# A change to a kernel

A Trainium2 kernel in raw Bass. Each change is traced through the code before it is run; then its result is given, and at the end why.

## The inputs

From the reference program:

~~~python
kernel_name = 'mk_adaln_ffn_d1_seqx_r2_412dc3'
~~~

The reference program's inputs, by name, type and shape:

~~~text
x: float32 [32, 128, 512]
itok_B_0_63: int32 [32]
L0_cond_W: float32 [64, 512, 512]
L0_cond_b: float32 [64, 512]
L0_ffn_w_gate: float32 [1536, 512]
L0_ffn_w_up: float32 [1536, 512]
L0_ffn_w_down: float32 [512, 1536]
~~~

## The kernel

This version passes the check below. Parts that the changes do not touch are left out, as marked.

~~~python
from contextlib import ExitStack
import concourse.bass as bass
from concourse import mybir
B, S, H = 32, 128, 512
CATS = 64
INNER = 1536
BLOCK = 32
P = 128
CHUNK = 512
CHUNKS = B * S // CHUNK
BPC = CHUNK // S
KH = H // P
NT = INNER // P
ROW = NT * CHUNK
PIECE_TILES = 3
PIECE = PIECE_TILES * CHUNK
Q = NT // PIECE_TILES
PIECES = Q * CHUNKS
WCOLS = INNER * H // P
WBLOCKS = WCOLS // BLOCK
TILE_BLOCKS = 512 // BLOCK
SLICES = 3
WSLICES = WCOLS // 512
BANKS = 6
FIRST_STEPS, LOOP_STEPS = 8, 6
HALF = 5
# ... lines 27 to 35 stand in the diff
ROUND = 1.5 * 2.0 ** 23
ROUND32 = ROUND * 32
RMAX = bass.bass_isa.ReduceOp.max
def adaln_ffn(nc, x, cats, cond_w, cond_b, w_gate, w_up, w_down, out):
    f32, f16, i16 = mybir.dt.float32, mybir.dt.float16, mybir.dt.int16
    i32, u16, bf16 = mybir.dt.int32, mybir.dt.uint16, mybir.dt.bfloat16
    ALU, ACT, AX = mybir.AluOpType, mybir.ActivationFunctionType, mybir.AxisListType
    gate_dram = nc.dram_tensor("gate_scratch", (PIECES, P, PIECE), f32, kind="Internal").ap()
    up_dram = nc.dram_tensor("up_scratch", (PIECES, P, PIECE), f32, kind="Internal").ap()
    gcode_dram = nc.dram_tensor("gate_code_scratch", (PIECES, P, PIECE), i16, kind="Internal").ap()
    ctx = ExitStack()
    with ctx:
        arena = ctx.enter_context(nc.sbuf_tensor("arena", [P, 207 * 1024], mybir.dt.uint8))
        base = nc.sbuf_base - 207 * 1024
        def place(name, offset, shape, dt):
            return nc.alloc_sbuf_tensor_at(name, [P] + shape, dt, offset=base + offset)
        K = 1024
        wt_gate = place("wt_gate", 0, [2, KH, INNER], f16)
        gate_ring = place("gate_ring", 0, [GSLOTS, PIECE], f32)
        cond_head = place("cond_head", 24 * K, [CHUNKS - 1, KH, CHUNK], f32)
        xq_head = place("xq_head", 24 * K, [CHUNKS - 1, 2, KH, CHUNK], f16)
        bias_rows = place("bias_rows", 80 * K, [H], f32)
        onehot = place("onehot", 82 * K, [B], f32)
        xcode = place("xcode", 84 * K, [KH * CHUNK], i16)
        wd_tile = place("wd_tile", 88 * K, [INNER], f32)
        mag = place("mag", 80 * K, [2, PIECE], i16)
        junk = place("junk", 86 * K, [PIECE], bf16)
        act_codes = place("act_codes", 0, [PIECES, PIECE], i16)
        wt_up = place("wt_up", 96 * K, [2, KH, INNER], f16)
        wt_down = place("wt_down", 120 * K, [2, NT, H], f16)
        w_ring = place("w_ring", 96 * K, [BPC, KH, H], f32)
        x_ring = place("x_ring", 128 * K, [BPC, H], f32)
        xt = place("xt", 136 * K, [2, KH, S], f32)
        R = 144 * K
        wf = place("wf", R, [WSLICES, 512], f32)
        ws = place("ws", R + 24 * K, [SLICES, 512], f32)
        wparts = place("wparts", R + 30 * K, [SLICES, 2, 512], f16)
        stage = place("stage", R + 36 * K, [2, PIECE_TILES, CHUNK], f32)
        code_ring = place("code_ring", R, [CSLOTS, PIECE], i16)
        sig = place("sig", R + 12 * K, [2, PIECE], f32)
        sigq = place("sigq", R + 24 * K, [2, PIECE], u16)
        sig_int = place("sig_int", R + 12 * K, [2, PIECE], i32)
        pcode = place("pcode", R + 24 * K, [2, PIECE], f32)
        cond_last = place("cond_last", R + 48 * K, [1, KH, CHUNK], f32)
# ... lines 80 to 89 stand in the diff
        ocode = place("ocode", R + 42 * K, [2, PIECE], i16)
        x_res = place("x_res", R + 48 * K, [2, H], f32)
        y_out = place("y_out", R + 52 * K, [2, H], f32)
        C = R + 56 * K
        wstep = place("wstep", C, [3, WBLOCKS], f32)
        wrecip = place("wrecip", C + 2304, [3, WBLOCKS], f32)
        ident32 = place("ident32", C + 4608, [P], f32)
        ident16 = place("ident16", C + 5120, [P], f16)
        bias = place("bias", C + 5376, [B, KH], f32)
        cat_f = place("cat_f", C + 5888, [B], f32)
        cat_row = place("cat_row", C + 6016, [B], i32)
        part_i = place("part_i", C + 6144, [1], i32)
        part_f = place("part_f", C + 6176, [1], f32)
        cond_max = place("cond_max", C + 6208, [CHUNKS + 1], f32)
        tile_max = place("tile_max", C + 6272, [2, PIECES + 1], f32)
        p_max = place("p_max", C + 6560, [2, FIRST_STEPS], f32)
        o_max = place("o_max", C + 6624, [2, USLOTS], f32)
        NS = 48
        scal = place("scal", C + 6688, [NS], f32)
        cat_id = place("cat_id", C + 6880, [B], i32)
        assert C + 7008 <= 207 * K
        def cond_chunk_at(i):
            last = isinstance(i, int) and i == CHUNKS - 1
            return cond_last[:, 0:1, :, :] if last else cond_head[:, bass.ds(i, 1), :, :]
        def xq_at(i, part):
            last = isinstance(i, int) and i == CHUNKS - 1
            return xq_last[:, 0:1, part, :, :] if last else xq_head[:, bass.ds(i, 1), part, :, :]
        def act_piece(n):
            return act_codes[:, bass.ds(n, 1), :].rearrange("p a n -> p (a n)")
        def up_slot(s):
            return up_head[:, s, :] if s < USLOTS - 2 else up_tail[:, s - USLOTS + 2, :]
        def gate_step(i, u):
            if isinstance(i, int) and i == 0:
# ... lines 123 to 130 stand in the diff
        def scalar_column():
            n = next(names)
            return scal[:, n:n + 1]
        psum = [ctx.enter_context(nc.psum_tensor(f"bank{n}", [P, CHUNK], f32)) for n in range(6)]
        wt_bank = ctx.enter_context(nc.psum_tensor("wt_bank", [P, 2, KH, P], f16))
        bias_bank = ctx.enter_context(nc.psum_tensor("bias_bank", [P, 512], f32))
        def sem(name):
            return ctx.enter_context(nc.semaphore(name))
        idx_in, bias_in, wgate_in, wup_in = sem("idx_in"), sem("bias_in"), sem("wgate_in"), sem("wup_in")
        w_in = [sem(f"w_in{n}") for n in range(BPC)]
        x_in = [sem(f"x_in{n}") for n in range(BPC)]
        consts, idents = sem("consts"), sem("idents")
        onehot_made, bias_summed, bias_ready = sem("onehot_made"), sem("bias_summed"), sem("bias_ready")
        x_turned, x_copied = sem("x_turned"), sem("x_copied")
        cond_done, cond_copied = sem("cond_done"), sem("cond_copied")
        w_scaled, w_rounded, w_stepped = sem("w_scaled"), sem("w_rounded"), sem("w_stepped")
        w_high, w_low, w_turned, wt_ready = sem("w_high"), sem("w_low"), sem("w_turned"), sem("wt_ready")
        wscale_ready = sem("wscale_ready")
        wblocks_maxed = sem("wblocks_maxed")
        wdown_tile_in, wdown_maxed = sem("wdown_tile_in"), sem("wdown_maxed")
        wdown_in = [sem(f"wdown_in{m}") for m in range(KH)]
        xcode_made, xhigh_made, xq_ready = sem("xcode_made"), sem("xhigh_made"), sem("xq_ready")
        tile_done, tile_copied, piece_maxed = sem("tile_done"), sem("tile_copied"), sem("piece_maxed")
        part_maxed = sem("part_maxed")
        stage_out = [sem(f"stage_out{n}") for n in range(2)]
# ... lines 156 to 162 stand in the diff
        umag_made, pmag_made, pmag_act, max_used = sem("umag_made"), sem("pmag_made"), sem("pmag_act"), sem("max_used")
        up_again_in = [sem(f"up_again_in{n}") for n in range(2)]
        ucode_made, prod_used = sem("ucode_made"), sem("prod_used")
        ocode_made, ohigh_made, o_ready = sem("ocode_made"), sem("ohigh_made"), sem("o_ready")
        xres_in = [sem(f"xres_in{n}") for n in range(2)]
        y_out_done = [sem(f"y_out_done{n}") for n in range(2)]
        out_done, y_made = sem("out_done"), sem("y_made")
        p_merged, o_merged = sem("p_merged"), sem("o_merged")
        part_max, all_max = sem("part_max"), sem("all_max")
        scalar_step, scale_ready = sem("scalar_step"), sem("scale_ready")
        pm = [scalar_column() for _ in range(8)]
        am = [scalar_column() for _ in range(8)]
        (WG, COND, WU, WD, GATE, ACTV, UP, PROD) = range(8)
        w_mul = [scalar_column() for _ in range(3)]
        w_div = [scalar_column() for _ in range(3)]
        s_x, k_x = scalar_column(), scalar_column()
        s_g, k_g, s_u, k_u = (scalar_column() for _ in range(4))
        c_p, s_p, k_p = (scalar_column() for _ in range(3))
        c_o, s_o, k_o, k_y = (scalar_column() for _ in range(4))
        tmp = [scalar_column() for _ in range(3)]
        R_X, R_GATE, R_ACT, R_UP, R_PROD = 1, 2, 3, 4, 5
        x_flat = x
# ... lines 185 to 190 left out
        def held(eng, value):
            if not isinstance(value, int):
                eng.compute_val(value)
            return value
        block = ctx.enter_context(nc.Block())
        @block.sync
        def _(sp):
            def load_x_batch(i, r, first):
                b = BPC * i + r
                if not first:
                    turned = held(sp, b - BPC + 1)
# ... lines 202 to 221 left out
            def load_chunk(i, gate_part):
                for r in range(BPC):
                    load_x_batch(i, r, False)
                    load_w_batch(i, r, False)
                    if gate_part is not None and r % 2 == 1:
                        at = SLICES * (gate_part + r // 2)
                        sp.dma_start(wf[:, at:at + SLICES, :], wg_view[:, at:at + SLICES, :]).then_inc(wgate_in, 16)
            load_chunk(1, 0)
            load_chunk(2, 2)
            with sp.Fori(3, CHUNKS) as i:
# ... lines 232 to 234 left out
            with sp.Fori(0, KH) as m:
# ... lines 236 to 240 left out
            for m in range(KH):
                sp.dma_start(wf_down[:, m, :], wd_view[:, m, :]).then_inc(wdown_in[m], 16)
            def load_gate(n, s):
                sp.dma_start(gate_ring[:, s, :], piece_rows(gate_dram, n)).then_inc(gate_in[s], 16)
            def gate_codes(i, last):
                for u in range(steps_of(i)):
                    n, s, _ = gate_step(i, u)
                    made = held(sp, n + 1)
                    sp.wait_ge(idx_in, 16)
                    sp.wait_ge(code_made, made)
                    sp.dma_start(piece_rows(gcode_dram, n), code_ring[:, s, :]).then_inc(gcode_out[s], 16)
                    if not last or u < LOOP_STEPS - GSLOTS:
                        load_gate(n + GSLOTS, s)
            sp.wait_ge(stage_out[0], 16 * PIECES // 2)
            sp.wait_ge(stage_out[1], 16 * PIECES // 2)
            sp.wait_ge(tile_done, NT * CHUNKS)
            for s in range(GSLOTS):
                load_gate(s, s)
            gate_codes(0, False)
            with sp.Fori(1, HALF - 1) as i:
                gate_codes(i, False)
# ... lines 262 to 271 stand in the diff
                    used = held(sp, PIECES + CSLOTS * turn + s - CSLOTS + 1)
                    sp.wait_ge(idx_in, 16)
                    sp.wait_ge(step_done, used)
                    load_codes(CSLOTS * turn + s, s)
            def load_up(n, s):
                sp.dma_start(up_slot(s), piece_rows(up_dram, n)).then_inc(up_in[s], 16)
            for n in range(2):
                sp.wait_ge(stage_out[n], 16 * (PIECES - 1))
            sp.wait_ge(tile_done, 2 * NT * CHUNKS)
            for s in range(USLOTS - 2):
                load_up(s, s)
            for n in range(2):
                sp.wait_ge(stage_out[n], 16 * PIECES)
            for s in range(USLOTS - 2, USLOTS):
                sp.wait_ge(umag_made, s - USLOTS + 3)
                load_up(s, s)
            with sp.Fori(1, (PIECES - 2) // USLOTS) as turn:
                for s in range(USLOTS):
                    used = held(sp, 2 + USLOTS * turn + s - USLOTS + 1)
                    sp.wait_ge(idx_in, 16)
                    sp.wait_ge(umag_made, used)
                    load_up(USLOTS * turn + s, s)
            def load_again(n, q):
                sp.dma_start(up_again[:, q % 2, :], piece_rows(up_dram, n)).then_inc(up_again_in[q % 2], 16)
            def load_x(b, r):
                sp.dma_start(x_res[:, r % 2, :], x_flat[bass.ds(b, 1), :, :].rearrange("a s d -> (a s) d"))\
                    .then_inc(xres_in[r % 2], 16)
# ... lines 299 to 304 stand in the diff
                load_again(q + 2, q)
            def finish_chunk(i, pairs_left, last):
                for r in range(BPC):
                    if r < pairs_left:
                        used = held(sp, Q * i + Q + r + 1)
                        sp.wait_ge(idx_in, 16)
                        sp.wait_ge(prod_used, used)
                        load_again(Q * i + Q + r + 2, r)
                    made = held(sp, BPC * i + r + 1)
                    sp.wait_ge(idx_in, 16)
                    sp.wait_ge(y_made, made)
                    sp.dma_start(out[bass.ds(BPC * i + r, 1), :, :].rearrange("a s h -> (a s) h"),
                                 y_out[:, r % 2, :]).then_inc(y_out_done[r % 2], 16)
                    if not last or r < 2:
                        load_x(BPC * i + r + 2, r)
            with sp.Fori(0, CHUNKS - 2) as i:
                finish_chunk(i, BPC, False)
            finish_chunk(CHUNKS - 2, 2, False)
            finish_chunk(CHUNKS - 1, 0, True)
            for r in range(2):
                sp.wait_ge(y_out_done[r], 16 * B // 2)
        @block.gpsimd
        def _(pool):
            nc.gpsimd.iota(part_i[:, :], pattern=[[0, 1]], base=0, channel_multiplier=1).then_inc(consts, 1)
            nc.gpsimd.memset(ident32[:, :], 0.0).then_inc(idents, 1)
            nc.gpsimd.memset(ident16[:, :], 0.0).then_inc(idents, 1)
            pool.wait_ge(idents, 2)
            for ident in (ident32, ident16):
                nc.gpsimd.affine_select(out=ident[:, :], in_=ident[:, :], compare_op=ALU.not_equal, fill=1.0,
                                        base=0, pattern=[[-1, P]], channel_multiplier=1).then_inc(idents, 1)
            def over_partitions(which):
                pool.wait_ge(part_max, which + 1)
                nc.gpsimd.partition_all_reduce(am[which], pm[which], P, RMAX).then_inc(all_max, 1)
            for which in (WG, COND, WU, WD, GATE):
                over_partitions(which)
            def codes(i):
                first = isinstance(i, int) and i == 0
                for u in range(steps_of(i)):
                    n, s, turn = gate_step(i, u)
                    loaded, stored = held(pool, 16 * turn + 16), held(pool, 16 * turn)
                    read = held(pool, n - GSLOTS + 1)
                    pool.wait_ge(scale_ready, R_GATE)
                    pool.wait_ge(gate_in[s], loaded)
                    if not first or u >= GSLOTS:
                        pool.wait_ge(gcode_out[s], stored)
# ... lines 350 to 364 stand in the diff
                codes(i)
            over_partitions(ACTV)
            with pool.Fori(0, PIECES // CSLOTS) as turn:
                for s in range(CSLOTS):
                    loaded, used = held(pool, 16 * turn + 16), held(pool, PIECES + CSLOTS * turn + s - 1)
                    made = held(pool, PIECES + CSLOTS * turn + s + 1)
                    if s < CSLOTS - 1:
                        pool.wait_ge(scale_ready, R_ACT)
                        pool.wait_ge(gcode_in[s], loaded)
                        pool.wait_ge(step_done, used)
                        nc.gpsimd.tensor_scalar(pcode[:, s % 2, :], code_ring[:, s, :], k_p, 0.0,
                                                ALU.mult, ALU.add).then_inc(pcode_pool, 1)
                    pool.wait_ge(scale_ready, R_ACT)
                    pool.wait_ge(sig_made, made)
                    nc.gpsimd.tensor_scalar(sig_int[:, s % 2, :], sig[:, s % 2, :], 65536.0, 0.0,
                                            ALU.mult, ALU.add).then_inc(sig_scaled, 1)
            over_partitions(UP)
            over_partitions(PROD)
        @block.scalar
        def _(act):
            act.dma_start(cat_row[0:CATS, :], cats.rearrange("(a n) -> a n", a=1).to_broadcast([CATS, B]))\
# ... lines 386 to 394 left out
            def high_part(w, it, j, first):
# ... lines 396 to 399 left out
                nc.scalar.activation(wparts[:, j, 0, :], ws[:, j, :], ACT.Copy, scale=w_mul[w])\
                    .then_inc(w_high, 1)
            def copy_wt(w, it, j):
                n = WSLICES * w + SLICES * it + j
                act.wait_ge(w_turned, n + 1)
                if w < 2:
                    dst = (wt_gate, wt_up)[w][:, :, :, bass.ds((SLICES * it + j) * P, P)]
                else:
                    dst = wt_down[:, :, 4 * j:4 * j + 4, bass.ds(it * P, P)]
                nc.scalar.activation(dst, wt_bank[:, :, :, :], ACT.Copy).then_inc(wt_ready, 1)
# ... lines 410 to 419 left out
            with act.Fori(1, 4) as i:
# ... lines 421 to 423 left out
            with act.Fori(5, CHUNKS) as i:
                cond_chunk(i, False, True)
            def copy_tile(i, n, first, dram, side):
                q, t = n // PIECE_TILES, NT * i + n
                done = 16 * (Q // 2) * i + 16 * (q // 2)
                if n % PIECE_TILES == 0 and (not first or q >= 2):
                    act.wait_ge(stage_out[q % 2], done)
                    act.wait_ge(piece_maxed, Q * i + q - 1)
                act.wait_ge(tile_done, t + 1)
                nc.scalar.activation(stage[:, q % 2, n % PIECE_TILES, :], psum[n % BANKS][:, :], ACT.Copy)\
                    .then_inc(tile_copied, 1)
                if n % PIECE_TILES == PIECE_TILES - 1:
                    act.wait_ge(tile_copied, t + 1)
                    act.dma_start(piece_rows(dram, Q * i + q - side * PIECES),
                                  stage[:, q % 2, :, :].rearrange("p t c -> p (t c)")).then_inc(stage_out[q % 2], 16)
# ... lines 439 to 450 left out
                        if n % 4 == 1:
                            high_part(w, it, n // 4, False)
                        if n % 4 == 3:
                            copy_wt(w, it, n // 4)
                if late:
                    copy_wt(w, it, SLICES - 1)
            gate_chunk(0, True, 1, True)
            with act.Fori(1, 4) as i:
                gate_chunk(i, False, 1, False)
            gate_chunk(4, False, 2, True)
            with act.Fori(5, CHUNKS) as i:
                gate_chunk(i, False, 2, False)
            def sigmoid(i, u):
                n, s, _ = gate_step(i, u)
                act.wait_ge(code_made, n + 1)
                if not (isinstance(i, int) and i == 0 and u < 2):
                    act.wait_ge(step_done, n - 1)
                nc.scalar.activation(sig[:, u % 2, :], code_ring[:, s, :], ACT.Sigmoid, scale=s_g)\
                    .then_inc(sig_made, 1)
                nc.scalar.activation(mag[:, u % 2, :], code_ring[:, s, :], ACT.Abs).then_inc(mag_made, 1)
            def up_chunk(i):
# ... lines 472 to 478 stand in the diff
                        u += 1
            up_chunk(0)
            with act.Fori(1, HALF) as i:
                up_chunk(i)
            n = 0
            for c, count in enumerate(ACT_STEPS):
                for t in range(NT):
                    copy_tile(CHUNKS + HALF + c, t, False, up_dram, 1)
                    if t < count:
                        act.wait_ge(gcode_in[n % CSLOTS], 16 * (n // CSLOTS) + 16)
                        act.wait_ge(step_done, PIECES + n - 1)
                        nc.scalar.activation(sig[:, n % 2, :], code_ring[:, n % CSLOTS, :], ACT.Sigmoid, scale=s_g)\
                            .then_inc(sig_made, 1)
                        if n % CSLOTS == CSLOTS - 1:
                            act.wait_ge(scale_ready, R_ACT)
# ... lines 494 to 516 stand in the diff
                    if not first or q >= 2:
                        act.wait_ge(prod_used, Q * i + q - 1)
                    nc.scalar.activation(ucode[:, q % 2, :], up_again[:, q % 2, :], ACT.Copy, scale=k_u)\
                        .then_inc(ucode_made, 1)
            act.wait_ge(umag_made, PIECES)
            up_codes(0, True)
            with act.Fori(1, CHUNKS) as i:
                up_codes(i, False)
        @block.tensor
        def _(pe):
            pe.wait_ge(idents, 4)
            def turn_x(i, r, first):
                b = BPC * i + r
                pe.wait_ge(x_in[r], 16 * i + 16)
                if not first or r >= 2:
                    pe.wait_ge(x_copied, b - 1)
                for k in range(KH):
                    mm = nc.tensor.transpose(psum[4 + r % 2][:, k * S:(k + 1) * S],
                                             x_ring[:, r, k * P:(k + 1) * P], ident32[:, :])
                mm.then_inc(x_turned, 1)
            def cond_matmul(i, r, first):
                b = BPC * i + r
# ... lines 539 to 556 left out
            def cond_chunk(i, first, last, weights):
                for r in range(BPC):
                    if r < BPC - 1:
                        turn_x(i, r + 1, first)
                    elif not last:
                        turn_x(i + 1, 0, False)
                    cond_matmul(i, r, first)
                    if weights and r >= 1:
                        turn_w(0, i - 4, r - 1, isinstance(i, int) and i == 4 and r == 1)
# ... lines 566 to 572 left out
            with pe.Fori(1, 4) as i:
                cond_chunk(i, False, False, False)
            cond_chunk(4, False, False, True)
            with pe.Fori(5, CHUNKS - 1) as i:
# ... lines 577 to 592 left out
            def gate_chunk(i, w, late):
                it = i if w == 1 else i - 4
                first = isinstance(i, int) and i == 0
# ... lines 596 to 605 left out
            with pe.Fori(1, 4) as i:
                gate_chunk(i, 1, False)
            gate_chunk(4, 2, True)
            with pe.Fori(5, CHUNKS - 1) as i:
                gate_chunk(i, 2, False)
            gate_chunk(CHUNKS - 1, 2, False)
            with pe.Fori(0, CHUNKS - 1) as i:
# ... lines 613 to 621 left out
            def down_chunk(i, h):
                for r in range(BPC):
                    pe.wait_ge(y_made, BPC * i + r - BPC + 1)
                    for k in range(NT):
                        if r == 0 and k % PIECE_TILES == 0:
                            pe.wait_ge(o_ready, Q * i + k // PIECE_TILES + 1)
# ... lines 628 to 638 left out
            with pe.Fori(1, CHUNKS // 2) as pair:
# ... lines 640 to 642 left out
        def _(dve):
            steps = [0]
            def link(ins):
                steps[0] += 1
                ins.then_inc(scalar_step, 1)
                dve.wait_ge(scalar_step, steps[0])
            V = nc.vector
            dve.wait_ge(consts, 1)
            link(V.tensor_copy(part_f[:, :], part_i[:, :]))
            dve.wait_ge(bias_in, 32)
            link(V.tensor_copy(cat_f[0:CATS, :], cat_row[0:CATS, :]))
            V.tensor_scalar(onehot[0:CATS, :], cat_f[0:CATS, :], part_f[0:CATS, 0:1], None,
                            ALU.is_equal).then_inc(onehot_made, 1)
            def weight_steps(w, which):
                link(V.tensor_scalar(wstep[:, w, :], wstep[:, w, :], 1.0 / W_QMAX, TINY, ALU.mult, ALU.max))
                link(V.reciprocal(wrecip[:, w, :], wstep[:, w, :]))
                V.tensor_reduce(pm[which], wstep[:, w, :], AX.X, ALU.max).then_inc(part_max, 1)
            def weight_scale(w, which):
                dve.wait_ge(all_max, which + 1)
                mul_i, div_i, e_i = (a.bitcast(i32) for a in (w_mul[w], w_div[w], tmp[1]))
                link(V.tensor_scalar(tmp[0], am[which], W_QMAX, None, ALU.mult))
                link(V.tensor_scalar(e_i, tmp[0].bitcast(i32), 23, None, ALU.logical_shift_right))
                link(V.tensor_scalar(tmp[2].bitcast(i32), e_i, -1.0, 268.0, ALU.mult, ALU.add))
                link(V.tensor_scalar(mul_i, tmp[2].bitcast(i32), 23, None, ALU.logical_shift_left))
                link(V.tensor_scalar(tmp[2].bitcast(i32), e_i, 14.0, None, ALU.subtract))
                steps[0] += 1
                V.tensor_scalar(div_i, tmp[2].bitcast(i32), 23, None, ALU.logical_shift_left).then_inc(scalar_step, 1)
                dve.wait_ge(scalar_step, steps[0])
                V.tensor_copy(tmp[0], am[which]).then_inc(wscale_ready, 1)
            def blocks(a, w, it, j):
                at = (SLICES * it + j) * TILE_BLOCKS
                return a[:, w, bass.ds(at, TILE_BLOCKS)].unsqueeze(2).to_broadcast([P, TILE_BLOCKS, BLOCK])
            def quantise_slice(w, it, j):
                n = WSLICES * w + SLICES * it + j
                src = wf[:, bass.ds(SLICES * it + j, 1), :].rearrange("p a (g e) -> p (a g) e", e=BLOCK)
                dst = ws[:, j, :].rearrange("p (g e) -> p g e", e=BLOCK)
                V.tensor_tensor(dst, src, blocks(wrecip, w, it, j), ALU.mult).then_inc(w_scaled, 1)
# ... lines 680 to 682 left out
                V.tensor_tensor(dst, dst, blocks(wstep, w, it, j), ALU.mult).then_inc(w_stepped, 1)
            def low_part(w, it, j):
                n = WSLICES * w + SLICES * it + j
                dve.wait_ge(w_high, n + 1)
                V.scalar_tensor_tensor(out=wparts[:, j, 1, :], in0=ws[:, j, :], scalar=w_mul[w], in1=wparts[:, j, 0, :],
                                       op0=ALU.mult, op1=ALU.subtract).then_inc(w_low, 1)
# ... lines 689 to 709 left out
            link(V.tensor_copy(bias[:, :, :], bias_bank[:, 0:KH * B].rearrange("p (k b) -> p b k", k=KH)))
# ... lines 711 to 728 left out
            with dve.Fori(4, CHUNKS - 1) as i:
                cond_chunk(i, True)
            def last_max(r):
                if r >= BPC - 2:
# ... lines 733 to 735 left out
                    at = CHUNKS - 1 if r == BPC - 2 else CHUNKS
                    link(V.tensor_reduce(cond_max[:, at:at + 1], cond_last[:, 0, :, cols], AX.XY, ALU.max,
# ... lines 738 to 747 left out
            link(V.tensor_scalar(s_x, am[COND], 1.0 / ACT_QMAX, TINY, ALU.mult, ALU.max))
            link(V.reciprocal(k_x, s_x))
            def split_codes(i, k=None):
                ks = slice(0, KH) if k is None else slice(k, k + 1)
                code = xcode[:, ks.start * CHUNK:ks.stop * CHUNK]
                count = KH + i if k is None else k + 1
                high, low = (xq_at(i, h)[:, :, ks, :].rearrange("p a k s -> p (a k s)") for h in range(2))
                V.tensor_scalar(high, code, ROUND32, ROUND32, ALU.add, ALU.subtract).then_inc(xhigh_made, 1)
                dve.wait_ge(xhigh_made, count)
                V.tensor_tensor(low, code, high, ALU.subtract).then_inc(xq_ready, 1)
                dve.wait_ge(xq_ready, count)
            def x_codes(i):
                whole = cond_chunk_at(i).rearrange("p a k s -> p (a k s)")
                V.tensor_scalar(xcode[:, :], whole, k_x, None, ALU.mult).then_inc(xcode_made, 1)
                dve.wait_ge(xcode_made, i + 1)
                split_codes(i)
            def piece_max(i, q, side):
                dve.wait_ge(tile_copied, NT * (CHUNKS * side + i) + PIECE_TILES * (q + 1))
                V.tensor_reduce(tile_max[:, side, bass.ds(Q * i + q, 1)], stage[:, q % 2, :, :].rearrange("p t c -> p (t c)"),
                                AX.X, ALU.max, apply_absolute_value=True).then_inc(piece_maxed, 1)
            def last_piece_max(side):
                for n, (a, b) in enumerate(((0, PIECE_TILES - 1), (PIECE_TILES - 1, PIECE_TILES))):
                    dve.wait_ge(tile_copied, NT * CHUNKS * (side + 1) - PIECE_TILES + b)
                    V.tensor_reduce(tile_max[:, side, PIECES - 1 + n:PIECES + n],
                                    stage[:, 1, a:b, :].rearrange("p t c -> p (t c)"),
# ... lines 773 to 779 left out
            def gate_chunk(i, w):
                it = i if w == 1 else i - 4
                last = isinstance(i, int) and i == CHUNKS - 1
                if not last:
                    x_codes(i + 1)
                for q in range(Q):
# ... lines 786 to 788 left out
                    if last and q == Q - 1:
# ... lines 790 to 811 left out
            V.tensor_scalar(xcode[:, :], cond_head[:, 0, :, :].rearrange("p k s -> p (k s)"), k_x, None, ALU.mult)\
# ... lines 813 to 819 left out
            link(V.tensor_reduce(wstep[:, 1, :], wf[:, :, :].rearrange("p n (g e) -> p (n g) e", e=BLOCK),
                                 AX.X, ALU.max, apply_absolute_value=True))
            late_chunk(0, 1, WU)
            with dve.Fori(1, 4) as i:
                gate_chunk(i, 1)
            x_codes(5)
            dve.wait_ge(wdown_maxed, KH + 1)
            for m in range(KH):
                dve.wait_ge(wdown_in[m], 16)
            late_chunk(4, 2, WD)
            with dve.Fori(5, CHUNKS - 2) as i:
                gate_chunk(i, 2)
            gate_chunk(CHUNKS - 2, 2)
            gate_chunk(CHUNKS - 1, 2)
            def step_from_max(which, values, unit, step, factor):
                V.tensor_reduce(pm[which], values, AX.X, ALU.max).then_inc(part_max, 1)
                dve.wait_ge(all_max, which + 1)
                link(V.tensor_scalar(tmp[0], am[which], unit, 1.0 / ACT_QMAX, ALU.mult, ALU.mult))
                link(V.tensor_scalar(step, tmp[0], TINY, None, ALU.max))
                link(V.reciprocal(tmp[1], step))
                V.tensor_scalar(factor, tmp[1], unit, None, ALU.mult).then_inc(scale_ready, 1)
            dve.wait_ge(part_maxed, 1)
            dve.wait_ge(piece_maxed, PIECES)
            link(V.tensor_scalar(tmp[2], s_x, w_div[0], None, ALU.mult))
            steps[0] += 1
            V.tensor_copy(tmp[0], tmp[2]).then_inc(scalar_step, 1)
# ... lines 846 to 873 stand in the diff
            def act_step(n):
                used = -(-(3 * K * (n + 1) - 24 * K) // (8 * K))
                if used > 0:
                    dve.wait_ge(tile_done, NT * (CHUNKS + min(used, CHUNKS - 1)))
                if n % CSLOTS == CSLOTS - 1:
                    dve.wait_ge(pcode_act, n // CSLOTS + 1)
                else:
                    dve.wait_ge(pcode_pool, n - n // CSLOTS + 1)
                dve.wait_ge(sig_scaled, n + 1)
# ... lines 883 to 903 stand in the diff
                last = c == len(ACT_STEPS) - 1
                for q in range(Q):
                    for _ in range((4, 3, 3, 0)[q] if last else (3, 3, 3, 2)[q]):
                        act_step(n)
# ... lines 908 to 914 stand in the diff
            assert n == PIECES
            dve.wait_ge(part_maxed, 2)
# ... lines 917 to 937 stand in the diff
                    k = USLOTS * turn + v + 2
                    done, umag_count = held(dve, k - 1), held(dve, k + 1)
                    if v in MAG_SLOT:
# ... lines 941 to 949 stand in the diff
            dve.wait_ge(scale_ready, R_PROD)
            link(V.tensor_scalar(k_y, s_o, w_div[2], None, ALU.mult))
            def product_codes(i, q, h, first):
                n = Q * i + q
                high, low = (o_parts[h][:, part, PIECE_TILES * q:PIECE_TILES * (q + 1), :]
                             .rearrange("p t c -> p (t c)") for part in range(2))
                dve.wait_ge(ucode_made, n + 1)
                V.scalar_tensor_tensor(out=ocode[:, q % 2, :], in0=act_piece(n), scalar=k_o, in1=ucode[:, q % 2, :],
                                       op0=ALU.mult, op1=ALU.mult).then_inc(prod_used, 1)
                dve.wait_ge(prod_used, n + 1)
                if not first and q == 0:
                    dve.wait_ge(out_done, BPC * (i - 1))
                V.tensor_scalar(high, ocode[:, q % 2, :], ROUND32, ROUND32, ALU.add, ALU.subtract)\
                    .then_inc(ohigh_made, 1)
                dve.wait_ge(ohigh_made, n + 1)
                V.tensor_tensor(low, ocode[:, q % 2, :], high, ALU.subtract).then_inc(o_ready, 1)
            def finish_tile(i, r, first):
                dve.wait_ge(out_done, BPC * i + r + 1)
                dve.wait_ge(xres_in[r % 2], 32 * i + (16 if r < 2 else 32))
                if not first or r >= 2:
                    dve.wait_ge(y_out_done[r % 2], 32 * i + (0 if r < 2 else 16))
                V.scalar_tensor_tensor(out=y_out[:, r % 2, :], in0=psum[r][:, :], scalar=k_y, in1=x_res[:, r % 2, :],
                                       op0=ALU.mult, op1=ALU.add).then_inc(y_made, 1)
            for q in range(Q):
                product_codes(0, q, 0, True)
            for q in range(Q):
                product_codes(1, q, 1, True)
                finish_tile(0, q, True)
            with dve.Fori(1, CHUNKS // 2) as pair:
                for h in range(2):
                    i = 2 * pair + h
                    for q in range(Q):
# ... lines 982 to 987 left out
def kernel(**inputs):
# ... lines 989 to 998 left out
    for i, (shape, dtype) in enumerate(_OUTS):
# ... lines 1000 to 1005 left out
~~~

## The check

Each version is built for the chip and then run in the instruction-level simulator with its race detector on. The run must end, and the outputs must be finite and agree with the reference within bounds. A version can fail by a data race, a semaphore race, a deadlock, NaN or inf, wrong values, a read of memory that it has not written, or a refusal by the build. The simulator fills memory that was never written with NaN and refuses most reads of bytes that still belong to an earlier tile.

## Change 1, to the kernel above

~~~diff
--- before.py
+++ after.py
@@ -27,9 +27,9 @@
 ACT_STEPS = (11, 11, 10)
 GSLOTS = 3
 CSLOTS = 4
-POOL_FIRST, POOL_LOOP = 5, 3
 USLOTS = 6
-MAG_SLOT = {1: 1, 3: 1, 4: 2, 5: 1}
+MAG_SLOT = {1: 1, 3: 2, 4: 3, 5: 4}
+MSLOTS = 3
 ACT_QMAX = 32767.0
 W_QMAX = 7.0
 TINY = 1e-12
@@ -80,10 +80,9 @@
         xq_last = place("xq_last", R + 48 * K, [1, 2, KH, CHUNK], f16)
         up_head = place("up_head", 96 * K, [USLOTS - 2, PIECE], f32)
         up_tail = place("up_tail", R + 36 * K, [2, PIECE], f32)
-        umag = place("umag", R, [2, PIECE], i16)
-        pmag = place("pmag", R + 6 * K, [3, PIECE], i16)
-        pjunk = place("pjunk", R + 15 * K, [2, PIECE], bf16)
-        pneg = place("pneg", R + 21 * K, [PIECE], i16)
+        umag = place("umag", R, [MSLOTS, PIECE], i16)
+        pmag = place("pmag", R + 9 * K, [5, PIECE], i16)
+        pjunk = place("pjunk", R + 48 * K, [2, PIECE], bf16)
         o_parts = [place("o_parts0", 96 * K, [2, NT, CHUNK], f16), place("o_parts1", R, [2, NT, CHUNK], f16)]
         up_again = place("up_again", R + 24 * K, [2, PIECE], f32)
         ucode = place("ucode", R + 36 * K, [2, PIECE], i16)
@@ -123,8 +122,6 @@
                 return u, u % GSLOTS, u // GSLOTS
             lead = FIRST_STEPS - LOOP_STEPS
             return LOOP_STEPS * i + lead + u, (lead + u) % GSLOTS, LOOP_STEPS // GSLOTS * i + (lead + u) // GSLOTS
-        def pool_step(i):
-            return POOL_FIRST if isinstance(i, int) and i == 0 else POOL_LOOP
         def steps_of(i):
             return FIRST_STEPS if isinstance(i, int) and i == 0 else LOOP_STEPS
         names = iter(range(NS))
@@ -156,7 +153,7 @@
         gate_in = [sem(f"gate_in{n}") for n in range(GSLOTS)]
         gcode_out = [sem(f"gcode_out{n}") for n in range(GSLOTS)]
         gcode_in = [sem(f"gcode_in{n}") for n in range(CSLOTS)]
-        code_made, sig_made, sigq_pool, sigq_made = sem("code_made"), sem("sig_made"), sem("sigq_pool"), sem("sigq_made")
+        code_made, sig_made, sigq_made = sem("code_made"), sem("sig_made"), sem("sigq_made")
         neg_made, mag_made, step_done = sem("neg_made"), sem("mag_made"), sem("step_done")
         sig_scaled, pcode_pool, pcode_act = sem("sig_scaled"), sem("pcode_pool"), sem("pcode_act")
         up_in = [sem(f"up_in{n}") for n in range(USLOTS)]
@@ -262,10 +259,10 @@
             gate_codes(HALF - 1, True)
             def load_codes(n, s):
                 sp.dma_start(code_ring[:, s, :], piece_rows(gcode_dram, n)).then_inc(gcode_in[s], 16)
-            sp.wait_ge(step_done, PIECES)
-            for s in range(GSLOTS):
-                sp.wait_ge(gcode_out[s], 16 * ((PIECES - s + GSLOTS - 1) // GSLOTS))
             for s in range(CSLOTS):
+                last = max(n for n in range(PIECES) if s in (n % GSLOTS, GSLOTS))
+                sp.wait_ge(step_done, last + 1)
+                sp.wait_ge(gcode_out[s % GSLOTS], 16 * (last // GSLOTS + 1))
                 load_codes(s, s)
             with sp.Fori(1, PIECES // CSLOTS) as turn:
                 for s in range(CSLOTS):
@@ -299,6 +296,8 @@
             sp.wait_ge(step_done, 2 * PIECES)
             for q in range(2):
                 load_again(q, q)
+            sp.wait_ge(max_used, PIECES)
+            for q in range(2):
                 load_x(q, q)
             for q in range(Q):
                 sp.wait_ge(prod_used, q + 1)
@@ -350,15 +349,6 @@
                         pool.wait_ge(step_done, read)
                     nc.gpsimd.tensor_scalar(code_ring[:, s, :], gate_ring[:, s, :], k_g, 0.0,
                                             ALU.mult, ALU.add).then_inc(code_made, 1)
-                    if u == pool_step(i) + 2:
-                        sigmoid_code(n - 2)
-            def sigmoid_code(n):
-                made, used = held(pool, n + 1), held(pool, n - 1)
-                pool.wait_ge(scale_ready, R_GATE)
-                pool.wait_ge(sig_made, made)
-                pool.wait_ge(step_done, used)
-                nc.gpsimd.tensor_scalar(sigq[:, 1, :], sig[:, 1, :], 65536.0, 65535.0,
-                                        ALU.mult, ALU.min).then_inc(sigq_pool, 1)
             pool.wait_ge(scale_ready, R_GATE)
             codes(0)
             with pool.Fori(1, HALF) as i:
@@ -472,7 +462,7 @@
                 u, steps = 0, steps_of(i)
                 for n in range(NT):
                     copy_tile(CHUNKS + i, n, False, up_dram, 1)
-                    if (n % 3 != 1) if steps == FIRST_STEPS else (n % 2 == 0):
+                    if (n % 3 != 1) if steps == FIRST_STEPS else (n in (0, 2, 3, 5, 6, 8)):
                         if isinstance(i, int) and i == 0 and u == 0:
                             act.wait_ge(scale_ready, R_GATE)
                         sigmoid(i, u)
@@ -494,23 +484,28 @@
                             nc.scalar.activation(pcode[:, n % 2, :], code_ring[:, n % CSLOTS, :], ACT.Copy, scale=k_p)\
                                 .then_inc(pcode_act, 1)
                         n += 1
-            def up_magnitude(src, k, piece):
-                nc.scalar.activation(umag[:, k % 2, :], src, ACT.Abs, scale=k_u).then_inc(umag_made, 1)
-                if k in MAG_SLOT:
-                    nc.scalar.activation(pmag[:, MAG_SLOT[k], :], act_piece(piece), ACT.Abs).then_inc(pmag_act, 1)
-            def up_magnitudes(turn):
+            def up_magnitude(src, slot):
+                nc.scalar.activation(umag[:, slot, :], src, ACT.Abs, scale=k_u).then_inc(umag_made, 1)
+            def act_magnitude(piece, slot):
+                nc.scalar.activation(pmag[:, slot, :], act_piece(piece), ACT.Abs).then_inc(pmag_act, 1)
+            def magnitudes(turn, first):
                 for v in range(USLOTS):
-                    used, loaded = held(act, USLOTS * turn + v + 1), held(act, 16 * turn + 16)
+                    used, loaded = held(act, USLOTS * turn + v + 3 - MSLOTS), held(act, 16 * turn + 16)
                     act.wait_ge(scale_ready, R_UP)
                     act.wait_ge(up_in[v], loaded)
-                    act.wait_ge(max_used, used)
-                    up_magnitude(up_slot(v), v, USLOTS * turn + v)
+                    if not first or v + 3 > MSLOTS:
+                        act.wait_ge(max_used, used)
+                    up_magnitude(up_slot(v), (v + 2) % MSLOTS)
+                    if v in MAG_SLOT:
+                        act_magnitude(USLOTS * turn + v, MAG_SLOT[v])
             act.wait_ge(step_done, 2 * PIECES)
+            act_magnitude(PIECES - 1, MAG_SLOT[USLOTS - 1])
             act.wait_ge(scale_ready, R_UP)
             for k in range(2):
-                up_magnitude(stage[:, k, :, :].rearrange("p t c -> p (t c)"), k, PIECES - 2 + k)
-            with act.Fori(0, (PIECES - 2) // USLOTS) as turn:
-                up_magnitudes(turn)
+                up_magnitude(stage[:, k, :, :].rearrange("p t c -> p (t c)"), k)
+            magnitudes(0, True)
+            with act.Fori(1, (PIECES - 2) // USLOTS) as turn:
+                magnitudes(turn, False)
             def up_codes(i, first):
                 for q in range(Q):
                     act.wait_ge(up_again_in[q % 2], 32 * i + (16 if q < 2 else 32))
@@ -846,28 +841,20 @@
             dve.wait_ge(scalar_step, steps[0])
             V.tensor_copy(tmp[1], s_x).then_inc(scale_ready, 1)
             step_from_max(GATE, tile_max[:, 0, :], tmp[2], s_g, k_g)
-            def magnitude(dst, src, negative, done, count):
-                V.tensor_scalar(negative, src, -1.0, None, ALU.mult).then_inc(neg_made, 1)
+            def magnitude(dst, src, count):
+                V.tensor_scalar(dst, src, -1.0, None, ALU.mult).then_inc(neg_made, 1)
                 dve.wait_ge(neg_made, count + 1)
-                V.tensor_tensor(dst, src, negative, ALU.max).then_inc(done, 1)
+                V.tensor_tensor(dst, src, dst, ALU.max).then_inc(pmag_made, 1)
             def max_step(i, u):
-                first, at = isinstance(i, int) and i == 0, pool_step(i)
-                n, own = gate_step(i, u)[0], u - (u > at)
-                if not first:
-                    own = (LOOP_STEPS - 1) * i + own + FIRST_STEPS - LOOP_STEPS
-                done, made, own = held(dve, n), held(dve, n + 1), held(dve, own + 1)
-                turn = held(dve, i + 1)
-                if u != at:
-                    dve.wait_ge(sig_made, made)
-                    V.tensor_scalar(sigq[:, u % 2, :], sig[:, u % 2, :], 65536.0, 65535.0, ALU.mult, ALU.min)\
-                        .then_inc(sigq_made, 1)
+                n = gate_step(i, u)[0]
+                done, made = held(dve, n), held(dve, n + 1)
+                dve.wait_ge(sig_made, made)
+                V.tensor_scalar(sigq[:, u % 2, :], sig[:, u % 2, :], 65536.0, 65535.0, ALU.mult, ALU.min)\
+                    .then_inc(sigq_made, 1)
                 dve.wait_ge(scale_ready, R_GATE)
                 dve.wait_ge(mag_made, made)
-                if u == at:
-                    dve.wait_ge(sigq_pool, turn)
-                else:
-                    dve.wait_ge(sigq_made, own)
-                if not (first and u == 0):
+                dve.wait_ge(sigq_made, made)
+                if not (isinstance(i, int) and i == 0 and u == 0):
                     dve.wait_ge(step_done, done)
                 V.tensor_tensor_reduce(junk[:, :], mag[:, u % 2, :], sigq[:, u % 2, :], 1.0, 0.0, ALU.mult, ALU.max,
                                        p_max[:, 0, u:u + 1]).then_inc(step_done, 1)
@@ -883,21 +870,24 @@
                 V.scalar_tensor_tensor(out=act_piece(n), in0=sig_int[:, n % 2, :], scalar=65535.0,
                                        in1=pcode[:, n % 2, :], op0=ALU.min, op1=ALU.mult).then_inc(step_done, 1)
             link(V.memset(p_max[:, 1, :], 0.0))
-            def up_chunk_max(i):
+            def up_chunk_max(i, last=False):
                 u = 0
-                for q, count in enumerate((2, 2, 2, 2) if steps_of(i) == FIRST_STEPS else (1, 2, 1, 2)):
+                for q, count in enumerate((2, 2, 2, 2) if steps_of(i) == FIRST_STEPS else (1, 2, 2, 1)):
                     for _ in range(count):
                         max_step(i, u)
                         u += 1
+                    if q == Q - 1:
+                        dve.wait_ge(step_done, gate_step(i, u)[0])
+                        V.tensor_tensor(p_max[:, 1, :], p_max[:, 1, :], p_max[:, 0, :], ALU.max).then_inc(p_merged, 1)
+                        dve.wait_ge(p_merged, i + 1)
+                        if last:
+                            link(V.tensor_scalar(c_p, s_g, 1.0 / 65536.0, None, ALU.mult))
+                            step_from_max(ACTV, p_max[:, 1, :], c_p, s_p, k_p)
                     piece_max(i, q, 1)
-                dve.wait_ge(step_done, gate_step(i, u)[0])
-                V.tensor_tensor(p_max[:, 1, :], p_max[:, 1, :], p_max[:, 0, :], ALU.max).then_inc(p_merged, 1)
-                dve.wait_ge(p_merged, i + 1)
             up_chunk_max(0)
-            with dve.Fori(1, HALF) as i:
+            with dve.Fori(1, HALF - 1) as i:
                 up_chunk_max(i)
-            link(V.tensor_scalar(c_p, s_g, 1.0 / 65536.0, None, ALU.mult))
-            step_from_max(ACTV, p_max[:, 1, :], c_p, s_p, k_p)
+            up_chunk_max(HALF - 1, True)
             dve.wait_ge(scale_ready, R_ACT)
             n = 0
             for c, count in enumerate(ACT_STEPS):
@@ -908,7 +898,7 @@
                         n += 1
                     if last and q == Q - 1:
                         dve.wait_ge(step_done, 2 * PIECES)
-                        magnitude(pmag[:, 0, :], act_piece(PIECES - 2), pneg[:, :], pmag_made, 0)
+                        magnitude(pmag[:, 0, :], act_piece(PIECES - 2), 0)
                         last_piece_max(1)
                     else:
                         piece_max(HALF + c, q, 1)
@@ -917,21 +907,21 @@
             dve.wait_ge(piece_maxed, 2 * PIECES)
             link(V.tensor_scalar(tmp[2], s_x, w_div[1], None, ALU.mult))
             step_from_max(UP, tile_max[:, 1, :], tmp[2], s_u, k_u)
-            def product_max(v, at, done, umag_count, pmag_sem, pmag_count, first):
+            def product_max(v, slot, at, done, umag_count, pmag_sem, pmag_count, first):
                 dve.wait_ge(scale_ready, R_UP)
                 dve.wait_ge(pmag_sem, pmag_count)
                 dve.wait_ge(umag_made, umag_count)
                 if not first:
                     dve.wait_ge(max_used, done)
-                V.tensor_tensor_reduce(pjunk[:, v % 2, :], pmag[:, at, :], umag[:, v % 2, :], 1.0, 0.0,
+                V.tensor_tensor_reduce(pjunk[:, v % 2, :], pmag[:, at, :], umag[:, slot, :], 1.0, 0.0,
                                        ALU.mult, ALU.max, o_max[:, 0, v:v + 1]).then_inc(max_used, 1)
             def merge(count, turn):
                 dve.wait_ge(max_used, count)
                 V.tensor_tensor(o_max[:, 1, :], o_max[:, 1, :], o_max[:, 0, :], ALU.max).then_inc(o_merged, 1)
                 dve.wait_ge(o_merged, turn)
             link(V.memset(o_max[:, :, :], 0.0))
-            product_max(0, 0, None, 1, pmag_made, 1, True)
-            product_max(1, 1, None, 2, pmag_act, 1, True)
+            product_max(0, 0, 0, None, 1, pmag_made, 1, True)
+            product_max(1, 1, MAG_SLOT[USLOTS - 1], None, 2, pmag_act, 1, True)
             merge(2, 1)
             with dve.Fori(0, (PIECES - 2) // USLOTS) as turn:
                 for v in range(USLOTS):
@@ -941,9 +931,10 @@
                         at, made, count = MAG_SLOT[v], pmag_act, len(MAG_SLOT) * turn + list(MAG_SLOT).index(v) + 2
                     else:
                         at, made, count = 0, pmag_made, 2 * turn + v // 2 + 2
-                        magnitude(pmag[:, 0, :], act_piece(k - 2), pneg[:, :], pmag_made,
-                                  2 * turn + v // 2 + 1)
-                    product_max(v, at, done, umag_count, made, held(dve, count), False)
+                        if v == 2:
+                            dve.wait_ge(max_used, k - 1)
+                        magnitude(pmag[:, 0, :], act_piece(k - 2), 2 * turn + v // 2 + 1)
+                    product_max(v, (v + 2) % MSLOTS, at, done, umag_count, made, held(dve, count), False)
                 merge(USLOTS * turn + USLOTS + 2, turn + 2)
             link(V.tensor_scalar(c_o, s_p, s_u, None, ALU.mult))
             step_from_max(PROD, o_max[:, 1, :], c_o, s_o, k_o)
~~~

### Trace

**1. Hunks, in order.**
- Constants: `POOL_FIRST, POOL_LOOP` go, `MAG_SLOT` becomes {1:1, 3:2, 4:3, 5:4}, `MSLOTS = 3`.
- Placement: `umag` 3 slots, `pmag` 5 slots, `pjunk` to R+48K, `pneg` gone.
- `pool_step` and `sigq_pool` removed.
- SP: per-slot waits before the first `load_codes`; `load_x` waits for `max_used`.
- Pool: `sigmoid_code` removed.
- ACT: sigmoids at tiles (0,2,3,5,6,8); `magnitudes` rewritten.
- DVE: in-place `magnitude`, a simpler `max_step`, merge and ACTV scale moved before the last `piece_max`, new slots in `product_max`.

**2. Placement.** PIECE = 1536, so an i16 slot is 3K. `umag` is R..R+9K and `pmag` R+9K..R+24K, ending where `up_again` starts. `pjunk` is R+48K..R+54K. Earlier tenants include `code_ring` (R..R+12K), `sig` (R+12K..R+24K) and `xq_last` (R+48K..R+56K); later ones are `x_res` (R+48K), `y_out` (R+52K) and `o_parts[1]` (R..R+24K).

Could a magnitude overwrite a live `code_ring` or `sig` slot? ACT waits `step_done, 2 * PIECES` = 64 before `act_magnitude`, and DVE waits the same before its first `magnitude`. By step 64 DVE had waited on `sig_scaled` and the pcode semaphores, so the readers of both buffers are finished.

Could `pjunk` overwrite `xq_last` during matmuls? The first product follows `last_piece_max(1)`, whose waits on `tile_copied` reach 192; ACT's copies waited on `tile_done`. The matmuls are over.

On the far side, SP now has `sp.wait_ge(max_used, PIECES)` before `load_x`. DVE's last `merge` waits 24+6+2 = 32 before `y_out` or `o_parts[1]` is written. Closed.

**3. Early reload of `code_ring`.** `last` for s=0,1,2,3 is 30, 31, 29, 31. The waits on `step_done` are 31, 32, 30, 32. Those on `gcode_out` are 176, 176, 160 and 176 (the last on semaphore 0). The stores per slot number 11, 11, 10, so each wait is for the full count; the Trainium skill says only the full count shows that a DMA has landed.

Is a slot still read? Phase one uses slot n%3. Slot 0's last piece is 30, and step 30 waits `sig_made` and `mag_made` at 31, so both ACT reads are complete. Pool's final write to slot 0 is code 30, already consumed. Pieces 0 to 3 of the scratch are covered by the semaphores waited on for their own loads.

Can ACT then start a phase-two sigmoid too soon? For n=0 it waits `step_done` 31, so `sig[0]`, used by step 30, is free. Step 31 uses slot 1; n=1 waits 32. Pool writes `pcode` over `sigq` only after R_ACT, which follows every step.

**4. `max_step` with Pool's share gone.** Every step increments `sigq_made` once and waits n+1; in the loop n = 6i+2+u, so i=1,u=0 gives n=8 and wait 9, the ninth write. Parity of u equals parity of n, so slots alternate.

Is `sigq[u % 2]` overwritten while step n-2 reads it? Step n-1 waited `step_done >= n-1` before its reduce, so step n-2 was complete. ACT's rewrite of `sig` and `mag` waits the same n-1. Pool's remaining `codes` wait for step n-3 through `read`. No printed wait on `sigq_pool` remains.

**5. Interleave of ACT and DVE.** In a middle chunk ACT issues tile 0, sig 0, tiles 1–2, sig 1, tile 3, sig 2, tiles 4–5, sig 3, tile 6, sig 4, tiles 7–8, sig 5, tiles 9–11. DVE issues step 0, piece 0, steps 1,2, piece 1, steps 3,4, piece 2, step 5, merge, piece 3.

Does a cycle arise? Sig 2 needs step 0, which needs only tile 0's successor sig 0. Piece 0 needs tile 2. Sig 3 needs step 1; sig 1 precedes it. Tile 6 needs piece 0. Sig 4 needs step 2. Sig 5 needs step 3, which follows piece 1 (tile 5). Tile 9 needs piece 1. The next chunk's tile 0 needs piece 2 (tile 8). All point backwards. Chunk 0 keeps 2,2,2,2 with tiles n%3 != 1.

**6. Moved merge and scale.** At i=4, `gate_step(4, 6)` is 32, so the merge waits for all steps. `p_merged` reaches 5 in order. Columns 6 and 7 retain chunk 0's values, harmless for a maximum.

Can `step_from_max(ACTV, ...)` hang before piece 3? It waits for Pool's `over_partitions(ACTV)`, which follows codes already consumed by the finished steps. ACT meanwhile may stop at its next tile 3, which waits for that piece 3; Pool needs nothing from that tile. Once the scale is out, DVE takes piece 3, and its tile 11 precedes ACT's stop. `link` is called with an integer i outside any `Fori`, so its Python counter stays true.

**7. In-place magnitude.** `dst` gets -src, `neg_made` is waited, then max(src, dst) lands exactly on in1. The operands coincide element by element, unlike the shifted overlap that the Trainium skill warns of on VectorE. Codes stay within about ±32767. Counts are 1 initially, then 2·turn+2 and 2·turn+3 for v=0 and 2.

Is `pmag[:, 0]` still read at the rewrite? For v=0 the preceding `merge` waited for everything. For v=2, `max_used, k - 1` is 3 in turn 0, so product k=2 has finished. It is 27 in turn 4, after product 26. Closed by the added wait.

**8. `umag` and ACT's `pmag` slots.** Product k reads `umag` slot (v+2)%3, equal to k%3. ACT's rewrite waits `USLOTS * turn + v`, that is k-2, proving product k-3 finished. Turn 0, v=0 fills unused slot 2 with no wait; v=1 waits 1 and reuses slot 0.

Slot 4 starts with piece 31, read by product 1. ACT rewrites it at turn 0, v=5 after `max_used >= 5`. Later reuse is six products apart against a wait trailing by two. `pmag_act` is 1, then 2,3,4,5 in turn 0; DVE waits 4·turn+index+2, giving the same values. At turn 4, v=5 it waits 21 and ACT makes 1+20. `umag_made` k+1 ends at 32, which `up_codes` wants.

`pjunk` slot v%2 was last written by product k-2, complete under `done` = k-1. SP's loads wait only for `umag_made`, and were all issued before its new `max_used` wait, so no cycle forms there.

**9. Weighing.** The riskiest new access is `pjunk` sharing bytes with `xq_last`, `x_res` and `y_out`. The earlier side closes with `last_piece_max` and the later with `sp.wait_ge(max_used, PIECES)` and the final `merge`. The early code reload closes with its per-slot waits. No count or slot is wrong in the printed lines, so the forecast is that the version passes.

Verdict before the run: it passes the check (chance of passing: 89 in 100).

### Result

The version passed the check.

## Why change 1 passed

A near version failed with a data race:

~~~text
RaceCondition: Single-core race (core 0)
WRITE(pmag_79) without proper synchronization with prior op READ(pmag_79) which is DVE instruction #493, but this WRITE is only synchronized with DVE instructions through #492.
Prior Instruction I-6263 : DVE TENSOR_TENSOR_REDUCE_MULT_MAX wait:S[max_used]>=R[DVE_tmp_6242] out=[dt.bfloat16@pjunk_80_set:[[3072, 128], [1, 1536]], dt.float32@o_max_100_set:[[12, 128], [1, 1]]] in=[dt.int16@pmag_79_set:[[7680, 128], [1, 1536]], dt.int16@umag_78_set+3072:[[4608, 128], [1, 1536]], 0, 1] isa_opcode=174 verify=True op_name=TENSOR_TENSOR_REDUCE_MULT_MAX rd1_en=True subdim=0 shape=CustomDveShape.TTSS imm2=0.0 row=1 perf_max=0 stateful=False 
[cut]
~~~

From that version to this one:

~~~diff
--- before.py
+++ after.py
@@ -932,4 +932,6 @@
                     else:
                         at, made, count = 0, pmag_made, 2 * turn + v // 2 + 2
+                        if v == 2:
+                            dve.wait_ge(max_used, k - 1)
                         magnitude(pmag[:, 0, :], act_piece(k - 2), 2 * turn + v // 2 + 1)
                     product_max(v, (v + 2) % MSLOTS, at, done, umag_count, made, held(dve, count), False)
~~~

`pmag[:, 0]` could most easily have broken. `magnitude` now writes the negative straight into `dst`, so its first instruction overwrites the slot that the `v == 0` product reads.

In turn 0 that product is k = 2 and raises `max_used` to 3. The `v == 1` product waits only for `done` = k - 1 = 2. At `v == 2`, k is 4, so `dve.wait_ge(max_used, k - 1)` asks for 3 and the read has completed. In turn 4 it asks for 27, the count after product 26. At `v == 0` the preceding `merge` already waits for every product.

The near version differs by exactly this `if v == 2` wait. Its message names a WRITE of `pmag_79` against DVE instruction #493, synchronised only through #492. The reader prints `pmag_79_set` without an offset (slot 0), `umag_78_set+3072` (slot 2 of 1536 elements) and column 0 of `o_max`: the `v == 0` product. The writer is not printed; it is likely the `tensor_scalar` of the `v == 2` magnitude.

Before the change the negative went to `pneg`, and the `neg_made` wait on that later DVE instruction likely protected the slot. The deciding rule is the message's: DVE issue order does not order this overwrite after the read. Neither version's chip behaviour was run.

The trace in hindsight. The forecast was right. Step 7 decided it, with the counts 3 and 27.

Three side remarks are false. Step 5: step 0 "needs only tile 0's successor sig 0"; in a middle chunk `max_step` also waits `step_done` at n, the previous chunk's last step, which still points backwards. Step 6: ACT does not get as far as its next tile 3; the sigmoid n = 2 after tile 2 waits `step_done` at `PIECES + n - 1` = 33, which needs `act_step(0)`, and DVE issues that only after piece 3. Tile 11 still precedes that stop, so no cycle forms. Step 8: "SP's loads wait only for `umag_made`"; the first four `load_up` calls follow waits on `stage_out` and `tile_done`, and the loop also waits `idx_in`. All are still issued before the `max_used` wait.

Step 9 ranks `pjunk` riskiest, while the near run shows the `pmag` wait was needed. The pass settles, for the simulator only, the `pjunk` reuse, the early `load_codes` and the ACT and DVE interleave.

To carry over. When a scratch buffer is dropped and a result is built in place, check that the first write to the destination, not just the last, waits for the previous reader's completion, even on the same VectorE queue.
